# A change to a kernel

A Trainium2 kernel in raw Bass. Each change is traced through the code before it is run; then its result is given, and at the end why.

## The inputs

From the reference program:

~~~python
kernel_name = 'mk_metaformer_d2_conv_nchw128_r4_e8d652'
~~~

The reference program's inputs, by name, type and shape:

~~~text
x: float32 [8, 32, 64, 64]
L0_conv_w1_real: float32 [32, 32, 32, 32]
L0_conv_w1_imag: float32 [32, 32, 32, 32]
L0_conv_w2_real: float32 [32, 32, 32, 32]
L0_conv_w2_imag: float32 [32, 32, 32, 32]
L0_ffn_gate_w: float32 [16, 32]
L0_ffn_gate_b: float32 [16]
L0_ffn_weight1: float32 [16, 33, 128]
L0_ffn_weight2: float32 [16, 129, 32]
L1_conv_w_d: float32 [32, 32, 9]
L1_conv_b_d: float32 [32]
L1_conv_w_u: float32 [32, 32, 9]
L1_conv_b_u: float32 [32]
L1_conv_w_r: float32 [32, 32, 9]
L1_conv_b_r: float32 [32]
L1_conv_w_l: float32 [32, 32, 9]
L1_conv_b_l: float32 [32]
L1_ffn_gate_w: float32 [16, 32]
L1_ffn_gate_b: float32 [16]
L1_ffn_weight1: float32 [16, 33, 128]
L1_ffn_weight2: float32 [16, 129, 32]
~~~

## The kernel

This version passes the check below. Parts that the changes do not touch are left out, as marked.

~~~python
from contextlib import ExitStack
import numpy as np
import concourse.bass as bass
from concourse import mybir
B, C, H, W = 8, 32, 64, 64
P = 128
BL, BH = P // C, B * C // P
TOK = H * W
KY = W // 2
NE, NHID = 16, 128
Q = 4
HO = H // Q
TAPS = 9
NT = TOK // P
BANK = 512
NW = 4
WRUN = W // NW
HB, MO = B // 2, P // 2
KYC = 4
NCH = KY // KYC
X8 = H // 2 // Q
WCOLS = 2 * X8 * KYC * 2 * C
NF = BH * TOK
LN_C_EPS, LN_T_EPS = (1e-6, 1e-6), 1e-5
MASKED = -3.0e38
F32 = mybir.dt.float32
BF16 = mybir.dt.bfloat16
ALU = mybir.AluOpType
ACT = mybir.ActivationFunctionType
AX_X = mybir.AxisListType.X
def build_kernel(nc, x_in, dft, wspec, conv_w, conv_b, gate_w, gate_b, w1, w2, b2, own, out):
    with ExitStack() as ctx:
        def sb(name, shape, dt=F32):
            return ctx.enter_context(nc.sbuf_tensor(name, shape, dt))
        def sem(name):
            return ctx.enter_context(nc.semaphore(name))
        RA, RB, RCD = sb("RA", [P, NF]), sb("RB", [P, NF]), sb("RCD", [P, 2 * NF])
        RC, RD = RCD[:, 0:NF], RCD[:, NF:2 * NF]
        RE = sb("RE", [P, 3 * WCOLS])
        PS = ctx.enter_context(nc.psum_tensor("PS", [P, 8, BANK], F32))
        dft_sb = sb("dft_sb", [P, 6, P])
        centre, ident, fwd_w, fwd_h, inv_h, inv_w = (dft_sb[:, i, :] for i in range(6))
        own_sb = sb("own_sb", [P, B])
        conv_sb = sb("conv_sb", [P, 4, 3, P])
        convb_sb, negb_sb = sb("convb_sb", [P, 4]), sb("negb_sb", [P, 4])
        gate_sb = sb("gate_sb", [P, 2, BL * NE])
        proj = sb("proj", [P, 2, P + BL * NE])
        gateb_sb = sb("gateb_sb", [P, 2])
        w1_sb = sb("w1_sb", [C + 1, NE, NHID])
        w2_sb, b2_sb = sb("w2_sb", [P, 2, NE, C]), sb("b2_sb", [C, 2, NE])
        eps_sb = sb("eps_sb", [P, 2])
        sums, std, rstd = sb("sums", [P, 256]), sb("std", [P, 256]), sb("rstd", [P, 256])
        cand, top8 = sb("cand", [P, 4 * 8]), sb("top8", [P, 8])
        negmax, expsum, rsum = sb("negmax", [P, 1]), sb("expsum", [P, 1]), sb("rsum", [P, 1])
        ones = sb("ones", [1, C])
        rs_row, rs_rep = sb("rs_row", [1, P]), sb("rs_rep", [C, P])
        pooled = sb("pooled", [C + 1, B, NE])
        hid = sb("hid", [P, NE, B])
        eout = sb("eout", [C, B, NE])
        espread = sb("espread", [P, B, C])
        warm = sb("warm", [P, P], BF16)
        s_x = [sem(f"x_loaded{i}") for i in range(8)]
        s_dft, s_par = sem("dft_loaded"), sem("params_loaded")
# ... lines 64 to 66 left out
        s_set, s_zero = sem("memsets_done"), sem("xb_zeroed")
        s_gp, s_gpc = sem("gate_projected"), sem("gate_copied")
# ... lines 69 to 73 left out
        s_mix, s_ma, s_md = sem("mixed"), sem("mix_drained_act"), sem("mix_drained_dve")
# ... lines 75 to 91 left out
        s_sc, s_ad = sem("scatter_full"), sem("scatter_added")
        s_ff, s_fd = sem("follower_full"), sem("follower_drained")
        s_st, s_cv = sem("state_ready"), sem("conv_ready")
        s_row, s_arc, s_pad = sem("row_fetched"), sem("row_archived"), sem("state_zeroed")
        s_ph = [sem(f"columns_in{j}") for j in range(Q)]
        s_php = [sem(f"columns_in_pool{j}") for j in range(Q)]
        s_co = [sem(f"conv_out{i}") for i in range(NW)]
        s_cop = sem("conv_out_pool")
        s_x3, s_x3d, s_out = sem("conv_added_pool"), sem("conv_added_dve"), sem("stored")
        N_SET, N_PAR = 5, 7
        def blk(region, n):
            return region[:, n * P:(n + 1) * P]
        def banks(b0, nb):
            return PS[:, b0:b0 + nb, :].rearrange("p k c -> p (k c)")
        XB = RB[:, :].rearrange("p (s x z r q b) -> p s x z r q b", s=2, x=X8, z=2 * KYC, r=2, q=Q)
        Z = RCD[:, :].rearrange("p (c x w n) -> p c x w n", c=NCH, x=X8, w=2)
        V = RA[:, :].rearrange("p (c x a r n) -> p c x a r n", c=NCH, x=X8, a=2, r=2)
        V_of_b = RA[:, :].rearrange("p (c m b) -> p c m b", c=NCH, b=B)
        WR = RE[:, :].rearrange("p (s a x y n) -> p s a x y n", s=3, a=2, x=X8, y=KYC)
        imtmp = RE[:, 0:2 * 1024].rearrange("p (s n) -> p s n", s=2)
        square = RE[:, 2 * WCOLS:3 * WCOLS].rearrange("p (s n) -> p s n", s=2)
        LT = RD[:, 0:TOK].rearrange("p (t h n) -> p t h n", h=BH, t=NT)
        L = (RB[:, 0:TOK], RC[:, 0:TOK])
        L2, E = RD[:, 0:TOK], RD[:, TOK:2 * TOK]
        WTOK = RE[:, 0:WCOLS].rearrange("p (t n) -> p t n", t=NT)
        XW = RD.rearrange("p (i b o v) -> p i b o v", i=Q, b=B, o=HO)
        XV = RE[:, 0:NF].rearrange("p (j b o v) -> p j b o v", j=Q, b=B, o=HO)
        XF = RB[:, :].rearrange("p (v j b o) -> p (v j) b o", v=HO, j=Q, b=B)
        CO = RD.rearrange("p (k i w t o) -> p k i w t o", k=NW, i=Q, w=WRUN, t=BH)
        X3 = RA[:, :].rearrange("p (k t i w o) -> p k t i w o", k=NW, t=BH, i=Q, w=WRUN)
        state = RE[:, 2 * WCOLS + 3072:2 * WCOLS + 3072 + 4 * B * (HO + 2)].rearrange(
            "p (s b v) -> p s b v", s=4, b=B)
        rowb = RE[:, NF:NF + 4 * P].rearrange("p (s b v) -> p s b v", s=4, b=B)
        def by_run(ap, k):
            return ap.rearrange("p (o i w) -> p i w o", o=HO, i=Q)[:, :, W - WRUN * (k + 1):W - WRUN * k, :]
        G_T1 = 0
        G_LT = (8, 12)
        LN0, EX0 = (0, 16), (8, 24)
        POOL_GROUPS = (1, 3, 5)
        LNS, EXS = (0, 13), (8, 21)
        def slot(j):
            return banks(2 * (j % 4), 2)
        def wait_drained(eng, j):
            eng.wait_ge(s_da, j // 2 + 1)
            if j >= 1:
                eng.wait_ge(s_dd, (j + 1) // 2)
        def wait_one_drained(eng, j):
            eng.wait_ge(s_dd if j % 2 else s_da, j // 2 + 1)
        def turn_slot(g):
            return banks(2 * (g % 2), 2)
        def dft_slot(g):
            return banks(4 + 2 * (g % 2), 2)
        def f1_pairs(g, i):
            o = RC.rearrange("p (t k r h) -> p t h r k", t=BH, k=KY, r=2)[:, g // 4, 16 * (g % 4):16 * (g % 4) + 16]
            return [(o, i.rearrange("p (h r k) -> p h r k", r=2, k=KY))]
        def t1_pairs(j):
            g = j - G_T1
            return [(RA[:, 1024 * g:1024 * g + 1024], slot(j))]
        def xb_pairs(c, bh):
            pairs = []
            for bl in range(BL):
                for q in range(Q):
                    i = PS[C * bl:C * bl + C, 2 * (c % 2) + bh, :].rearrange("p (z q r x) -> p q z r x", q=Q, r=2, x=X8)
                    o = XB[C * q:C * q + C, c % 2, :, :, :, q, bh * BL + bl].rearrange("p x z r -> p z r x")
                    pairs.append((o, i[:, q]))
            return pairs
        def z_bank(c, k):
            return RCD[:, 2048 * c + BANK * k:2048 * c + BANK * (k + 1)]
        def t2_pairs(c):
            pairs = []
            for bh in range(BH):
                o = RB[:, :].rearrange("p (t k b o) -> p t b k o", t=BH, k=KY, b=BL)[:, bh, :, KYC * c:KYC * c + KYC]
                i = turn_slot(c)[:, BANK * bh:BANK * (bh + 1)].rearrange("p (b y o) -> p b y o", b=BL, y=KYC)
                pairs.append((o, i))
            return pairs
        def if2_pairs(g):
            o = RD.rearrange("p (t h r k) -> p t k r h", t=BH, h=H, r=2)[:, g % 2, 8 * (g // 2):8 * (g // 2) + 8]
            return [(o, dft_slot(g).rearrange("p (k r h) -> p k r h", k=8, r=2))]
        def t3_pairs(g):
            return [(RB[:, 1024 * g:1024 * g + 1024], turn_slot(g))]
        def xw_pairs(g, i):
            i = i.rearrange("p (b o i v) -> p i b o v", b=BL, o=4, i=Q)
            return [(XW[:, k, :, 4 * (g % 4):4 * (g % 4) + 4, :].rearrange("p (b t) o v -> p t b o v", t=BH)[:, g // 4],
                     i[:, k]) for k in range(Q)]
        FED = (5, 9)
        def ln_slot(g):
            return banks(2 * (g % 4), 2)
        def lt_pair(l, j):
            g = j - G_LT[l]
            if l == 0:
                return L[0][:, 1024 * g:1024 * g + 1024], slot(j)
            return by_run(L[1], g), slot(j).rearrange("p (i w o) -> p i w o", i=Q, w=WRUN)
        def part(x, l, g):
            if l == 0:
                return x[:, 1024 * g:1024 * g + 1024]
            return x.rearrange("p (h w) -> p h w", w=W)[:, :, W - WRUN * (g + 1):W - WRUN * g]
        CW = (E, RC[:, TOK:2 * TOK])
        def centred(l, g):
            return RB[:, 1024 * (7 - g):1024 * (8 - g)] if l else RA[:, 1024 * g:1024 * g + 1024]
        def row_count(s, t):
            return 127 * (s // 2) + 63 * (s % 2) + t + 1
        def half_count(s, t, h):
            return 2 * row_count(s, t) - 1 + h
        def state_slot(s, u):
            return (u + 3 * (s % 2)) % 4
        def conv_bank(u, h):
            return PS[:, 2 * h + u % 2, 0:HB * HO].rearrange("p (b v) -> p b v", b=HB)
        def row_at(image, s, q, u):
            if s % 2:
                q, u = HO - 1 - q, Q - 1 - u
            if image is XF:
                return XF[:, bass.ds(Q * q + u, 1)].rearrange("p a b o -> p (a b) o")
            qs = bass.ds(q, 1)
            if image is XW:
                return XW[:, u, :, qs, :].rearrange("p b o v -> p b (o v)")
            return XV[:, u, :, :, qs].rearrange("p b o v -> p b (o v)")
        SRC, DST = (XW, XW, XV, XF), (XW, XW, XF, XF)
        MOVED = (5, 5, 4, 2)
        def on_pool(n, m):
            return m == 3 or (m == 2 and n % 2 == 0)
        def wait_columns(eng, j):
            share = sum(on_pool(j, i) for i in range(Q))
            eng.wait_ge(s_ph[j], 16 * (Q * len(MOVED) - share))
            eng.wait_ge(s_php[j], 16 * share)
        def move_rows(eng, n, mine, sems):
            o1 = HO - sum(MOVED[:n])
            o0 = o1 - MOVED[n]
            eng.wait_ge(s_arc, 63 + 63 - Q * o0)
            for j in range(Q):
                for i in range(Q):
                    if mine(j, i):
                        eng.dma_start(XV[C * i:C * i + C, j, :, o0:o1, :],
                                      XW[C * j:C * j + C, i, :, o0:o1, :]).then_inc(sems[j], 16)
        def move_columns(eng, v0, v1, mine, done):
            k = NW - 1 - v0 // (HO // NW)
            w0 = Q * v0 % WRUN
            eng.wait_ge(s_arc, 3 * 63 + 63 - Q * v0)
            for i in range(Q):
                for bl in range(BL):
                    if mine(i, bl):
                        eng.dma_start(CO[C * bl:C * bl + C, k, i, w0:w0 + Q * (v1 - v0)],
                                      XF[C * i:C * i + C, Q * v0:Q * v1, BH * bl:BH * bl + BH, :]
                                      ).then_inc(done, 16)
        def add_conv(eng, k, bh, done):
            eng.tensor_tensor(X3[:, k, bh], CO[:, k, :, :, bh], by_run(RC[:, TOK * bh:TOK * (bh + 1)], k),
                              ALU.add).then_inc(done, 1)
        block = ctx.enter_context(nc.Block())
        @block.sync
        def _(sp):
            for g in range(8):
                sp.dma_start(RA[:, 1024 * g:1024 * g + 1024], x_in[:, 1024 * g:1024 * g + 1024]).then_inc(s_x[g], 16)
            for c in range(2):
                sp.dma_start(RE[:, WCOLS * c:WCOLS * (c + 1)], wspec[c]).then_inc(s_wc[c], 16)
            for o, i in ((conv_sb, conv_w), (convb_sb, conv_b), (gate_sb, gate_w), (gateb_sb, gate_b),
                         (w2_sb, w2), (b2_sb, b2), (own_sb, own)):
                sp.dma_start(o[:], i).then_inc(s_par, 16)
            sp.dma_start(w1_sb[:], w1[0]).then_inc(s_w1[0], 16)
            for c in range(2, NCH):
                if c == 2:
                    sp.wait_ge(s_sum, 8)
                else:
                    sp.wait_ge(s_mix, 4 * (c - 2))
                sp.dma_start(RE[:, WCOLS * (c % 3):WCOLS * (c % 3 + 1)], wspec[c]).then_inc(s_wc[c % 3], 16)
            sp.wait_ge(s_t0, NCH)
            sp.wait_ge(s_t1, NCH)
            sp.dma_start(RC, x_in).then_inc(s_xr, 16)
            sp.wait_ge(s_h, 1)
            sp.dma_start(w1_sb[:], w1[1]).then_inc(s_w1[1], 16)
            for n in range(len(MOVED)):
                move_rows(sp, n, lambda j, i: n < len(MOVED) - 1 or not on_pool(j, i), s_ph)
            for k in range(3):
                move_columns(sp, 12 - 4 * k, 16 - 4 * k, lambda i, bl: True, s_co[k])
            move_columns(sp, 2, 4, lambda i, bl: True, s_co[3])
            move_columns(sp, 0, 2, lambda i, bl: not on_pool(i, bl), s_co[3])
            for i in range(2 * NW):
                halves = out.rearrange("p (k t a n) -> p k a t n", k=NW, t=BH, a=2)
                done = RA[:, :].rearrange("p (k t a n) -> p k a t n", k=NW, t=BH, a=2)
                sp.wait_ge(s_ad, 16 + 2 * (i + 1))
                sp.dma_start(halves[:, i // 2, i % 2], done[:, i // 2, i % 2]).then_inc(s_out, 16)
            sp.wait_ge(s_out, 16 * 2 * NW)
        @block.gpsimd
        def _(pool):
            pool.memset(RB[:, :], 0.0).then_inc(s_zero, 1)
            def squares(l):
                for g in POOL_GROUPS:
                    pool.wait_ge(s_xc, 8 * l + g + 1)
                    pool.wait_ge(s_sum, EX0[l] + g - 1)
                    xc = centred(l, g)
                    pool.tensor_tensor(square[:, 1, 0:1024], xc, xc, ALU.mult).then_inc(s_sqp, 1)
            squares(0)
            pool.memset(state, 0.0).then_inc(s_pad, 1)
            move_rows(pool, len(MOVED) - 1, on_pool, s_php)
            for k in range(NW - 1):
                pool.wait_ge(s_co[k], 16 * Q * BL)
                for bh in range(BH):
                    add_conv(pool, k, bh, s_x3)
            move_columns(pool, 0, 2, on_pool, s_cop)
            squares(1)
        @block.tensor
        def _(pe):
            def group(j, ins, rhs):
                for n, lhs in enumerate(ins):
                    if rhs is None:
                        m = pe.transpose(blk(slot(j), n), lhs, ident)
                    else:
                        m = pe.matmul(blk(slot(j), n), lhs, rhs, start=True, stop=True)
                m.then_inc(s_full, 1)
            def centre_group(ln, g):
# ... lines 300 to 313 left out
            def norm_tokens(ln, follow):
                def follower(g):
                    pe.wait_ge(s_nrm, 8 * ln + g + 1)
                    follow(g).then_inc(s_ff, 1)
                if ln == 1:
                    follower(0)
                for g in range(2 * ln, 4):
                    centre_group(ln, g)
                for g in range(ln, 8):
                    follower(g)
                    if 1 <= g < 5:
                        centre_group(ln, g + 3)
            def keep_warm(bank, n):
                for _ in range(n):
                    pe.matmul(PS[:, bank, 0:P], warm[:, :], warm[:, :], start=True, stop=True)
            pe.wait_ge(s_set, N_SET)
            keep_warm(7, 42)
            pe.wait_ge(s_dft, 16)
            def dft_w(g):
                for n in range(8):
                    m = pe.matmul(blk(ln_slot(g), n), blk(RD, 8 * g + n), fwd_w, start=True, stop=True)
                return m
            norm_tokens(0, dft_w)
            pe.wait_ge(s_fd, 8)
            pe.wait_ge(s_par, 16 * N_PAR)
            for l in range(2):
                m = pe.matmul(PS[:, 6 + l, 0:BL * NE], centre, gate_sb[:, l, :], start=True, stop=True)
            m.then_inc(s_gp, 1)
            for g in range(8):
                if g == 3:
                    pe.wait_ge(s_gpc, 1)
                if g >= 4:
                    wait_one_drained(pe, G_T1 + g - 4)
# ... lines 347 to 360 left out
            def mix(c):
# ... lines 362 to 364 left out
                for k in range(4):
                    if c >= 1:
                        pe.wait_ge(s_md if k < 2 else s_ma, 2 * (c - 1) + k % 2 + 1)
                    for n in range(8):
                        x, y = divmod(8 * k + n, KYC)
                        for a in range(2):
                            o = PS[64 * a:64 * a + 64, 4 + k, :].rearrange("p (x w y o) -> p x y w o", x=2, w=2, y=KYC)
                            m = pe.matmul(o[:, x % 2, y],
                                          XB[:, c % 2, x, 2 * y + a].rearrange("p r q b -> p (r q b)"),
                                          WR[:, c % 3, a, x, y, :], start=True, stop=True)
                    m.then_inc(s_mix, 1)
            spectrum(0)
            for c in range(NCH):
# ... lines 378 to 395 left out
            def turn(g, ins):
                for n, lhs in enumerate(ins):
                    m = pe.transpose(blk(turn_slot(g), n), lhs, ident)
                m.then_inc(s_tf, 1)
            def turn_spectrum(c):
                pe.wait_ge(s_comb, max(c + 1, NCH - 1))
                if c >= 2:
                    pe.wait_ge(s_td, c - 1)
                turn(c, [V_of_b[:, c, :, b] for b in range(B)])
            def dft_h(g):
                pe.wait_ge(s_td, 2 * (g // 2) + 2)
                if g >= 2:
                    pe.wait_ge(s_dr, g - 1)
                for n in range(8):
                    m = pe.matmul(blk(dft_slot(g), n), blk(RB, KY * (g % 2) + 8 * (g // 2) + n), inv_h,
                                  start=True, stop=True)
                m.then_inc(s_df, 1)
# ... lines 413 to 421 left out
            def turn_image(g):
                if g == 0:
                    pe.wait_ge(s_dr, 7)
                if g == 4:
                    pe.wait_ge(s_dr, 8)
                pe.wait_ge(s_td, 8 + max(g - 1, 0))
                turn(g, [blk(RD, 8 * g + n) for n in range(8)])
            def dft_w_back(g):
                pe.wait_ge(s_td, 8 + g + 1)
                if g < 2:
                    pe.wait_ge(s_dr, 7 + g)
                else:
                    pe.wait_ge(s_res, g - 1)
                for n in range(8):
                    m = pe.matmul(blk(dft_slot(g), n), blk(RB, 8 * g + n), inv_w, start=True, stop=True)
                m.then_inc(s_if1, 1)
            turn_image(0)
            turn_image(1)
            for g in range(8):
                dft_w_back(g)
                if g + 2 < 8:
                    turn_image(g + 2)
            def experts(l):
                if l == 0:
                    pe.wait_ge(s_gpc, 3)
                    pe.wait_ge(s_res, 6)
                    keep_warm(0, 16)
                    pe.wait_ge(s_res, 8)
                if l == 1:
                    pe.wait_ge(s_st, half_count(3, H - 1, 1))
                for g in range(8):
                    if l == 1:
                        if g < 6:
                            pe.wait_ge(s_x3, 2 * (g // 2) + 2)
# ... lines 456 to 474 left out
                def pool_tokens(g):
                    pe.wait_ge(s_wtd, 4 * l + g + 1)
                    for t in range(8 * g, 8 * g + 8):
                        for bh in range(BH):
                            m = pe.matmul(PS[:, 4 + bh, 0:P], blk(centred(l, 2 * (t // 8) + bh), t % 8), WTOK[:, t, :],
                                          start=(t == 0), stop=(t == NT - 1))
                    return m
                for g in range(4):
# ... lines 483 to 490 left out
                    if g == 1:
                        pe.wait_ge(s_rr, l + 1)
                        pe.matmul(PS[0:C, 7, 0:P], ones[:, :], rs_row[:, :], start=True, stop=True).then_inc(s_rb, 1)
                    if g >= 1:
                        pool_tokens(g - 1)
# ... lines 496 to 513 left out
                for k in range(16):
# ... lines 515 to 521 left out
                    pe.matmul(PS[:, 4 + k % 4, :], espread[:, BL * bh:BL * bh + BL, :].rearrange("p b o -> p (b o)"), rhs,
                              start=True, stop=True).then_inc(s_sc, 1)
                    if l == 0 and k in FED:
                        centre_group(1, FED.index(k))
            experts(0)
            def turn_rows(g):
                for n in range(8):
                    bl, hb = divmod(n, 2)
                    m = pe.transpose(blk(ln_slot(g), n), blk(RA, 8 * g + BL * hb + bl), ident)
                return m
            norm_tokens(1, turn_rows)
            pe.wait_ge(s_fd, 16)
            pe.wait_ge(s_pad, 1)
            for s in range(4):
                def step(q, u):
                    for h in range(2):
                        pe.wait_ge(s_st, half_count(s, Q * q + u - 1, h))
                        for d in range(3):
                            prev = state[:, state_slot(s, u - 1), HB * h:HB * (h + 1), d:d + HO]
                            for o in range(2):
                                m = pe.matmul(conv_bank(u, h)[MO * o:MO * (o + 1)],
                                              conv_sb[:, s, d, MO * o:MO * (o + 1)], prev,
                                              start=(d == 0), stop=(d == 2))
                        m.then_inc(s_cv, 1)
                for u in range(1, Q):
                    step(0, u)
                with pe.Fori(1, HO) as q:
                    for u in range(Q):
                        step(q, u)
            experts(1)
        @block.scalar
        def _(act):
            act.dma_start(dft_sb[:], dft).then_inc(s_dft, 16)
            def root(n, first, width, eps):
                act.wait_ge(s_sum, n + 1)
                act.activation(std[:, first:first + width], sums[:, first:first + width], ACT.Sqrt, bias=eps,
                               scale=1.0 / C).then_inc(s_std, 1)
            def norm_tokens(ln, pairs):
                def drain_follower(g):
                    act.wait_ge(s_ff, 8 * ln + g + 1)
                    for o, i in pairs(g, ln_slot(g)):
                        m = act.copy(o, i)
                    m.then_inc(s_fd, 1)
                for g in range(8):
                    if g == 4 - 2 * ln:
                        drain_follower(0)
                    if g >= 4:
                        drain_follower(g - 3)
                    act.wait_ge(s_cen, 8 * ln + g + 1)
                    if LN0[ln] + g >= 2:
                        act.wait_ge(s_sum, LN0[ln] + g - 1)
                    act.activation(square[:, g % 2, 0:1024], ln_slot(g), ACT.Square).then_inc(s_sq, 1)
                    if ln == 1 and g < 2:
                        root(LN0[1] + g, 32 * g, 32, eps_sb[:, 0:1])
                    elif g >= 1 + 2 * ln:
                        root(LN0[ln] + g - 1, 32 * (g - 1), 32, eps_sb[:, 0:1])
                root(LN0[ln] + 7, 224, 32, eps_sb[:, 0:1])
                for g in range(5, 8):
                    drain_follower(g)
            def drain(j, pairs):
                act.wait_ge(s_full, j + 1)
                for o, i in pairs(j):
                    m = act.copy(o, i)
                m.then_inc(s_da, 1)
            act.wait_ge(s_set, N_SET)
            norm_tokens(0, f1_pairs)
            for j in range(G_T1, G_T1 + 8, 2):
                drain(j, t1_pairs)
            def spread(c):
                act.wait_ge(s_f2, c + 1)
                if c == 0:
                    act.wait_ge(s_zero, 1)
                if c >= 2:
                    act.wait_ge(s_mix, 4 * (c - 1))
                for o, i in xb_pairs(c, 1):
                    m = act.copy(o, i)
                m.then_inc(s_xba, 1)
            spread(0)
            for c in range(NCH):
                if c + 1 < NCH:
                    spread(c + 1)
                for k in (2, 3):
                    act.wait_ge(s_mix, 4 * c + k + 1)
                    act.copy(z_bank(c, k), PS[:, 4 + k, :]).then_inc(s_ma, 1)
            for c in range(NCH):
# ... lines 607 to 610 left out
            for first, pairs in ((0, t2_pairs), (8, t3_pairs)):
                for g in range(8):
                    act.wait_ge(s_tf, first + g + 1)
                    for o, i in pairs(g):
                        m = act.copy(o, i)
                    m.then_inc(s_td, 1)
            def experts(l):
                for g in range(8):
                    act.wait_ge(s_pr, 8 * l + g + 1)
                    xc = PS[:, 4 * (g % 2):4 * (g % 2) + 4, 0:384].rearrange("p k (j n) -> p k j n", j=2)[:, :, :, 0:P]
                    t0, bh = 8 * (g // 2), g % 2
                    raw = PS[:, 4 * (g % 2):4 * (g % 2) + 4, 0:384].rearrange("p k (j n) -> p k j n", j=2)[:, :, :, P:]
                    act.copy(LT[:, t0:t0 + 8, bh, :].rearrange("p (k j) n -> p k j n", j=2), raw)
                    if g not in POOL_GROUPS:
                        act.wait_ge(s_sum, EX0[l] + g - 1)
                        act.activation(square[:, g % 2, 0:1024].rearrange("p (k j n) -> p k j n", k=4, j=2), xc,
                                       ACT.Square).then_inc(s_sq, 1)
                    act.copy(centred(l, g).rearrange("p (k j n) -> p k j n", k=4, j=2), xc).then_inc(s_xc, 1)
                    if g >= 1:
                        root(EX0[l] + g - 1, 32 * (g - 1), 32, eps_sb[:, 1:2])
                root(EX0[l] + 7, 224, 32, eps_sb[:, 1:2])
                for j in range(G_LT[l], G_LT[l] + 4):
                    act.wait_ge(s_full, j + 1)
                    o, i = lt_pair(l, j)
                    act.activation(o, i, ACT.Identity, bias=gateb_sb[:, l:l + 1]).then_inc(s_ld, 1)
                act.wait_ge(s_nm, l + 1)
                act.activation(E, L[l], ACT.Exp, bias=negmax[:, :], accum_out=expsum[:, :]).then_inc(s_exp, 1)
                if l == 1:
                    for k in range(NW):
                        act.wait_ge(s_msk, 4 + k + 1)
                        act.copy(CW[1][:, 1024 * k:1024 * k + 1024].rearrange("p (i w o) -> p i w o", i=Q, w=WRUN),
                                 by_run(E, k)).then_inc(s_ord, 1)
                act.wait_ge(s_rt, l + 1)
                act.copy(rs_row[:, :], PS[0:1, 6, 0:P]).then_inc(s_rr, 1)
                act.wait_ge(s_rb, l + 1)
                act.copy(rs_rep[:, :], PS[0:C, 7, 0:P]).then_inc(s_rp, 1)
                act.wait_ge(s_h, l + 1)
                act.activation(hid[:, :, :].rearrange("p e b -> p (e b)"), PS[:, 6, 0:P], ACT.Gelu).then_inc(s_g, 1)
            act.wait_ge(s_par, 16 * N_PAR)
            experts(0)
            norm_tokens(1, xw_pairs)
            for s in range(4):
                def fetch(s, q, u):
                    act.activation(rowb[:, u], row_at(SRC[s], s, q, u), ACT.Identity,
                                   bias=convb_sb[:, s:s + 1]).then_inc(s_row, 1)
                def archive(q, u):
                    act.copy(row_at(DST[s], s, q, u), state[:, state_slot(s, u), :, 1:1 + HO]).then_inc(s_arc, 1)
                def step(q, u):
                    act.wait_ge(s_st, half_count(s, Q * q + u, 1))
                    fetch(s, q + (u + 2) // Q, (u + 2) % Q)
                    archive(q, u)
                def last(u):
                    act.wait_ge(s_st, half_count(s, H - Q + u, 1))
                    archive(HO - 1, u)
                if s == 0:
                    act.wait_ge(s_fd, 16)
# ... lines 667 to 688 left out
                    fetch(s + 1, 0, 2)
            experts(1)
        @block.vector
        def _(dve):
            dve.memset(eps_sb[:, 0:1], LN_C_EPS[0]).then_inc(s_set, 1)
            dve.memset(eps_sb[:, 1:2], LN_T_EPS).then_inc(s_set, 1)
            dve.memset(ones[:, :], 1.0).then_inc(s_set, 1)
            dve.memset(pooled[C:C + 1, :, :], 1.0).then_inc(s_set, 1)
            dve.memset(warm[:, :], 0.0).then_inc(s_set, 1)
            def norm_tokens(ln):
                def total(g):
                    dve.wait_ge(s_sq, LNS[ln] + g + 1)
                    dve.tensor_reduce(sums[:, 32 * g:32 * g + 32],
                                      square[:, g % 2, 0:1024].rearrange("p (a c) -> p a c", c=C), AX_X,
                                      ALU.add).then_inc(s_sum, 1)
                def norm(g):
                    r = rstd[:, 32 * g:32 * g + 32]
                    dve.wait_ge(s_std, LN0[ln] + g + 1)
                    dve.reciprocal(r, std[:, 32 * g:32 * g + 32]).then_inc(s_rec, 1)
                    dve.wait_ge(s_rec, LN0[ln] + g + 1)
                    if ln == 0:
                        m = dve.tensor_tensor(RD[:, 1024 * g:1024 * g + 1024].rearrange("p (a c) -> p a c", c=C),
                                              ln_slot(g).rearrange("p (a c) -> p a c", c=C),
                                              r.unsqueeze(2).to_broadcast([P, 32, C]), ALU.mult)
                    else:
                        for hb in range(2):
                            k = slice(BANK * hb, BANK * (hb + 1))
                            m = dve.tensor_tensor(
                                RA[:, 1024 * g:1024 * g + 1024][:, k].rearrange("p (b j c) -> p j b c", b=BL, j=Q),
                                ln_slot(g)[:, k].rearrange("p (j b c) -> p j b c", b=BL, j=Q),
                                r[:, 16 * hb:16 * hb + 16].rearrange("p (j b) -> p j b", b=BL).unsqueeze(3)
                                .to_broadcast([P, Q, BL, C]), ALU.mult)
                    m.then_inc(s_nrm, 1)
                def add_experts(first, last):
                    for k in range(first, last):
                        x2 = RC[:, BANK * k:BANK * (k + 1)]
                        dve.wait_ge(s_sc, k + 1)
                        dve.tensor_tensor(x2, PS[:, 4 + k % 4, :], x2, ALU.add).then_inc(s_ad, 1)
                if ln == 0:
                    total(0)
                    total(1)
                    norm(0)
                    total(2)
                    norm(1)
                    total(3)
                    norm(2)
                else:
                    add_experts(0, FED[0] + 1)
                    total(0)
                    add_experts(FED[0] + 1, FED[1] + 1)
                    norm(0)
                    total(1)
                    add_experts(FED[1] + 1, 16)
                    norm(1)
                    total(2)
                    total(3)
                    norm(2)
                for g in range(3, 8):
                    if g < 7:
                        total(g + 1)
                    norm(g)
            def drain(j, pairs):
                dve.wait_ge(s_full, j + 1)
                for o, i in pairs(j):
                    m = dve.tensor_copy(o, i)
                m.then_inc(s_dd, 1)
            norm_tokens(0)
            dve.wait_ge(s_gp, 1)
            dve.tensor_copy(proj[:, :, P:], PS[:, 6:8, 0:BL * NE]).then_inc(s_gpc, 1)
            for j in range(G_T1 + 1, G_T1 + 8, 2):
                drain(j, t1_pairs)
            def spread(c):
                dve.wait_ge(s_f2, c + 1)
                if c == 0:
                    dve.wait_ge(s_zero, 1)
                if c >= 2:
                    dve.wait_ge(s_mix, 4 * (c - 1))
                for o, i in xb_pairs(c, 0):
                    m = dve.tensor_copy(o, i)
                m.then_inc(s_xbd, 1)
            spread(0)
            for c in range(NCH):
                if c + 1 < NCH:
                    spread(c + 1)
                for k in (0, 1):
                    dve.wait_ge(s_mix, 4 * c + k + 1)
                    dve.tensor_copy(z_bank(c, k), PS[:, 4 + k, :]).then_inc(s_md, 1)
            dve.tensor_scalar(negb_sb[:, :], convb_sb[:, :], -1.0, None, ALU.mult).then_inc(s_gpc, 1)
            dve.tensor_copy(proj[:, :, 0:P], centre.unsqueeze(1).to_broadcast([P, 2, P])).then_inc(s_gpc, 1)
            for c in range(NCH):
                dve.wait_ge(s_t0, c + 1)
                dve.wait_ge(s_tmp, c + 1)
                by_re = banks(4 * (c % 2), 2).rearrange("p (x a r n) -> p x a r n", x=X8, a=2, r=2)
                by_im = imtmp[:, c % 2, :].rearrange("p (x a r n) -> p x a r n", x=X8, a=2, r=2)
                dve.tensor_tensor(V[:, c, :, :, 0, :], by_re[:, :, :, 0, :], by_im[:, :, :, 1, :], ALU.subtract)
                dve.tensor_tensor(V[:, c, :, :, 1, :], by_re[:, :, :, 1, :], by_im[:, :, :, 0, :],
                                  ALU.add).then_inc(s_comb, 1)
# ... lines 786 to 795 left out
            def experts(l):
                def total(g):
                    if g in POOL_GROUPS:
                        dve.wait_ge(s_sqp, 3 * l + g // 2 + 1)
                    else:
                        dve.wait_ge(s_sq, EXS[l] + (g + 1) // 2 + 1)
                    dve.tensor_reduce(sums[:, 32 * g:32 * g + 32],
                                      square[:, g % 2, 0:1024].rearrange("p (a c) -> p a c", c=C), AX_X,
                                      ALU.add).then_inc(s_sum, 1)
                def scale(g):
                    t0, bh = 8 * (g // 2), g % 2
                    r = rstd[:, :].rearrange("p (t h b) -> p h t b", h=BH, b=BL)[:, bh, t0:t0 + 8, :]
                    dve.wait_ge(s_std, EX0[l] + g + 1)
                    dve.reciprocal(r, std[:, 32 * g:32 * g + 32].rearrange("p (t b) -> p t b", b=BL)
                                   ).then_inc(s_rec, 1)
                    dve.wait_ge(s_rec, EX0[l] + g + 1)
                    lt = LT[:, t0:t0 + 8, bh, :].rearrange("p t (b e) -> p t b e", e=NE)
                    dve.tensor_tensor(lt, lt, r.unsqueeze(3).to_broadcast([P, 8, BL, NE]), ALU.mult).then_inc(s_lg, 1)
                total(0)
                if l == 1:
# ... lines 816 to 830 left out
                dve.wait_ge(s_mx, l + 1)
                dve.tensor_scalar(negmax[:, :], top8[:, 0:1], -1.0, None, ALU.mult).then_inc(s_nm, 1)
                dve.match_replace(L2, top8[:, :], L[l], MASKED).then_inc(s_rep, 1)
                dve.wait_ge(s_exp, l + 1)
                dve.reciprocal(rsum[:, :], expsum[:, :]).then_inc(s_rs, 1)
                dve.wait_ge(s_rep, l + 1)
                def mask(g):
                    left, chosen = (part(x, l, g) for x in (L2, E))
                    dve.scalar_tensor_tensor(out=chosen, in0=left, scalar=MASKED / 2, in1=chosen,
                                             op0=ALU.is_le, op1=ALU.mult).then_inc(s_msk, 1)
                def weigh(g):
                    dve.wait_ge(s_wt, 4 * l + g + 1)
                    dve.tensor_tensor(WTOK[:, 8 * g:8 * g + 8, :].rearrange("p t (b e) -> p (t b) e", e=NE),
                                      banks(2 * (g % 2), 2).rearrange("p (a e) -> p a e", e=NE),
                                      rstd[:, 64 * g:64 * g + 64].unsqueeze(2).to_broadcast([P, 64, NE]),
                                      ALU.mult).then_inc(s_wtd, 1)
                mask(0)
                mask(1)
# ... lines 849 to 871 left out
                dve.scalar_tensor_tensor(out=espread[:, :, :],
                                         in0=PS[:, 4, 0:C].unsqueeze(1).to_broadcast([P, B, C]),
                                         scalar=rsum[:, :], in1=own_sb[:, :].unsqueeze(2).to_broadcast([P, B, C]),
                                         op0=ALU.mult, op1=ALU.mult).then_inc(s_os, 1)
                if l == 1:
                    for k in range(16):
# ... lines 878 to 883 left out
            for s in range(4):
                if s % 2 == 0:
# ... lines 886 to 890 left out
                    for h in range(2):
                        k = slice(HB * h, HB * (h + 1))
                        dve.tensor_copy(state[:, 0, k, 1:1 + HO], row_at(SRC[s], s, 0, 0)[:, k, :]).then_inc(s_st, 1)
                def step(q, u):
                    dve.wait_ge(s_row, 63 * s + Q * q + u)
                    for h in range(2):
                        k = slice(HB * h, HB * (h + 1))
                        dve.wait_ge(s_cv, 2 * (63 * s + Q * q + u - 1) + h + 1)
                        dve.scalar_tensor_tensor(out=state[:, state_slot(s, u), k, 1:1 + HO], in0=conv_bank(u, h),
                                                 scalar=negb_sb[:, s:s + 1], in1=rowb[:, u, k],
                                                 op0=ALU.max, op1=ALU.add).then_inc(s_st, 1)
                for u in range(1, Q):
                    step(0, u)
                with dve.Fori(1, HO) as q:
                    for u in range(Q):
                        step(q, u)
            experts(1)
def dft_tables():
    f = np.float64
    centre = np.eye(P, dtype=f) - np.kron(np.eye(BL), np.full((C, C), 1.0 / C))
    w, ky = np.arange(W), np.arange(KY)
    a = 2 * np.pi * np.outer(w, ky) / W
    fwd_w = np.kron(np.eye(2), np.concatenate([np.cos(a), -np.sin(a)], 1) / W)
    h, kx = np.arange(H), np.arange(H)
    a = 2 * np.pi * np.outer(h, kx) / H
    c, s = np.cos(a), np.sin(a)
    full = np.array([[c, -s], [s, c]]) / H
# ... lines 918 to 926 left out
def banded(w):
    m = np.zeros((Q, C, 3, Q, C), w.dtype)
    for d in range(3):
        for i in range(Q):
            for j in range(Q):
                k = Q * (d - 1) + i - j + TAPS // 2
                if 0 <= k < TAPS:
                    m[i, :, d, j, :] = w[:, :, k].T
    return m.reshape(P, 3, P)
def kernel(**inputs):
    import concourse.bacc as bacc
    from concourse.bass_utils import run_bass_kernel_spmd
    a = {k: np.asarray(v) for k, v in inputs.items()}
    x = a["x"].reshape(BH, BL, C, TOK).transpose(1, 2, 0, 3).reshape(P, NF)
    ws = np.stack([np.stack([a[f"L0_conv_w{n}_{p}"] for p in ("real", "imag")]) for n in (1, 2)])
    ws = ws.reshape(2, 2, C, C, Q, X8, NCH, KYC).transpose(6, 4, 2, 0, 5, 7, 1, 3).reshape(NCH, P, WCOLS)
    conv_w = np.stack([banded(a[f"L1_conv_w_{s}"]) for s in "durl"], 1)
    conv_b = np.stack([np.tile(a[f"L1_conv_b_{s}"], Q) for s in "durl"], 1)
    gate = np.zeros((BL, C, 2, BL, NE), np.float32)
    for l in range(2):
        for b in range(BL):
            gate[b, :, l, b, :] = a[f"L{l}_ffn_gate_w"].T
    gate_b = np.stack([np.tile(a[f"L{l}_ffn_gate_b"], B) for l in range(2)], 1)
    w1 = np.stack([a[f"L{l}_ffn_weight1"].transpose(1, 0, 2) for l in range(2)])
    w2 = np.stack([a[f"L{l}_ffn_weight2"][:, :NHID].transpose(1, 0, 2) for l in range(2)], 1)
    b2 = np.stack([a[f"L{l}_ffn_weight2"][:, NHID].T for l in range(2)], 1)
    own = np.repeat(np.eye(B, dtype=np.float32), NE, 0)
    arrays = {"x_in": x, "dft": dft_tables(), "wspec": ws, "conv_w": conv_w, "conv_b": conv_b,
              "gate_w": gate.reshape(P, 2, BL * NE), "gate_b": gate_b, "w1": w1, "w2": w2, "b2": b2, "own": own}
    arrays = {k: np.ascontiguousarray(v) for k, v in arrays.items()}
    nc = bacc.Bacc("TRN2", target_bir_lowering=False, num_devices=1)
    args = [nc.dram_tensor(k, v.shape, F32, kind="ExternalInput").ap() for k, v in arrays.items()]
    args.append(nc.dram_tensor("out", (P, NF), F32, kind="ExternalOutput").ap())
# ... lines 960 to 965 left out
~~~

## The check

Each version is built for the chip and then run in the instruction-level simulator with its race detector on. The run must end, and the outputs must be finite and agree with the reference within bounds. A version can fail by a data race, a semaphore race, a deadlock, NaN or inf, wrong values, a read of memory that it has not written, or a refusal by the build. The simulator fills memory that was never written with NaN and refuses most reads of bytes that still belong to an earlier tile.

## Change 1, to the kernel above

~~~diff
--- before.py
+++ after.py
@@ -42,7 +42,7 @@
         centre, ident, fwd_w, fwd_h, inv_h, inv_w = (dft_sb[:, i, :] for i in range(6))
         own_sb = sb("own_sb", [P, B])
         conv_sb = sb("conv_sb", [P, 4, 3, P])
-        convb_sb, negb_sb = sb("convb_sb", [P, 4]), sb("negb_sb", [P, 4])
+        biasT, ones_bf = sb("biasT", [P, 4, P], BF16), sb("ones_bf", [P, HB * HO], BF16)
         gate_sb = sb("gate_sb", [P, 2, BL * NE])
         proj = sb("proj", [P, 2, P + BL * NE])
         gateb_sb = sb("gateb_sb", [P, 2])
@@ -98,7 +98,8 @@
         s_co = [sem(f"conv_out{i}") for i in range(NW)]
         s_cop = sem("conv_out_pool")
         s_x3, s_x3d, s_out = sem("conv_added_pool"), sem("conv_added_dve"), sem("stored")
-        N_SET, N_PAR = 5, 7
+        s_bz, s_brow, s_split = sem("bias_rows_zeroed"), sem("bias_rows_loaded"), sem("bias_split")
+        N_SET, N_PAR = 6, 6
         def blk(region, n):
             return region[:, n * P:(n + 1) * P]
         def banks(b0, nb):
@@ -121,6 +122,8 @@
         X3 = RA[:, :].rearrange("p (k t i w o) -> p k t i w o", k=NW, t=BH, i=Q, w=WRUN)
         state = RE[:, 2 * WCOLS + 3072:2 * WCOLS + 3072 + 4 * B * (HO + 2)].rearrange(
             "p (s b v) -> p s b v", s=4, b=B)
+        brow = RE[:, NF:NF + 4 * P].rearrange("p (s n) -> p s n", s=4)
+        rest = RE[:, NF + 4 * P:NF + 8 * P].rearrange("p (s n) -> p s n", s=4)
         rowb = RE[:, NF:NF + 4 * P].rearrange("p (s b v) -> p s b v", s=4, b=B)
         def by_run(ap, k):
             return ap.rearrange("p (o i w) -> p i w o", o=HO, i=Q)[:, :, W - WRUN * (k + 1):W - WRUN * k, :]
@@ -242,7 +245,7 @@
                 sp.dma_start(RA[:, 1024 * g:1024 * g + 1024], x_in[:, 1024 * g:1024 * g + 1024]).then_inc(s_x[g], 16)
             for c in range(2):
                 sp.dma_start(RE[:, WCOLS * c:WCOLS * (c + 1)], wspec[c]).then_inc(s_wc[c], 16)
-            for o, i in ((conv_sb, conv_w), (convb_sb, conv_b), (gate_sb, gate_w), (gateb_sb, gate_b),
+            for o, i in ((conv_sb, conv_w), (gate_sb, gate_w), (gateb_sb, gate_b),
                          (w2_sb, w2), (b2_sb, b2), (own_sb, own)):
                 sp.dma_start(o[:], i).then_inc(s_par, 16)
             sp.dma_start(w1_sb[:], w1[0]).then_inc(s_w1[0], 16)
@@ -255,6 +258,9 @@
             sp.wait_ge(s_t0, NCH)
             sp.wait_ge(s_t1, NCH)
             sp.dma_start(RC, x_in).then_inc(s_xr, 16)
+            sp.wait_ge(s_bz, 1)
+            for p in (0, 2 * C, 3 * C):
+                sp.dma_start(brow[p:p + 1], conv_b).then_inc(s_brow, 16)
             sp.wait_ge(s_h, 1)
             sp.dma_start(w1_sb[:], w1[1]).then_inc(s_w1[1], 16)
             for n in range(len(MOVED)):
@@ -278,6 +284,20 @@
                     pool.wait_ge(s_sum, EX0[l] + g - 1)
                     xc = centred(l, g)
                     pool.tensor_tensor(square[:, 1, 0:1024], xc, xc, ALU.mult).then_inc(s_sqp, 1)
+            def split_bias():
+                pool.wait_ge(s_mix, 4 * 6)
+                pool.memset(brow, 0.0).then_inc(s_bz, 1)
+                pool.wait_ge(s_brow, 16 * 3)
+                pool.tensor_copy(biasT[:, :, :], brow).then_inc(s_split, 1)
+                pool.wait_ge(s_split, 1)
+                pool.tensor_tensor(rest, brow, biasT[:, :, :], ALU.subtract).then_inc(s_split, 1)
+                pool.wait_ge(s_split, 2)
+                pool.tensor_copy(biasT[2 * C:P], rest[2 * C:P]).then_inc(s_split, 1)
+                pool.wait_ge(s_split, 3)
+                pool.tensor_tensor(brow[3 * C:P], rest[3 * C:P], biasT[3 * C:P], ALU.subtract).then_inc(s_split, 1)
+                pool.wait_ge(s_split, 4)
+                pool.tensor_copy(biasT[3 * C:P], brow[3 * C:P]).then_inc(s_split, 1)
+            split_bias()
             squares(0)
             pool.memset(state, 0.0).then_inc(s_pad, 1)
             move_rows(pool, len(MOVED) - 1, on_pool, s_php)
@@ -443,7 +463,7 @@
                     turn_image(g + 2)
             def experts(l):
                 if l == 0:
-                    pe.wait_ge(s_gpc, 3)
+                    pe.wait_ge(s_gpc, 2)
                     pe.wait_ge(s_res, 6)
                     keep_warm(0, 16)
                     pe.wait_ge(s_res, 8)
@@ -532,16 +552,20 @@
             norm_tokens(1, turn_rows)
             pe.wait_ge(s_fd, 16)
             pe.wait_ge(s_pad, 1)
+            pe.wait_ge(s_split, 5)
             for s in range(4):
                 def step(q, u):
                     for h in range(2):
+                        for o in range(2):
+                            pe.matmul(conv_bank(u, h)[MO * o:MO * (o + 1)], biasT[:, s, MO * o:MO * (o + 1)],
+                                      ones_bf[:, :], start=True, stop=False)
                         pe.wait_ge(s_st, half_count(s, Q * q + u - 1, h))
                         for d in range(3):
                             prev = state[:, state_slot(s, u - 1), HB * h:HB * (h + 1), d:d + HO]
                             for o in range(2):
                                 m = pe.matmul(conv_bank(u, h)[MO * o:MO * (o + 1)],
                                               conv_sb[:, s, d, MO * o:MO * (o + 1)], prev,
-                                              start=(d == 0), stop=(d == 2))
+                                              start=False, stop=(d == 2))
                         m.then_inc(s_cv, 1)
                 for u in range(1, Q):
                     step(0, u)
@@ -647,12 +671,12 @@
                 act.wait_ge(s_h, l + 1)
                 act.activation(hid[:, :, :].rearrange("p e b -> p (e b)"), PS[:, 6, 0:P], ACT.Gelu).then_inc(s_g, 1)
             act.wait_ge(s_par, 16 * N_PAR)
+            act.wait_ge(s_split, 5)
             experts(0)
             norm_tokens(1, xw_pairs)
             for s in range(4):
                 def fetch(s, q, u):
-                    act.activation(rowb[:, u], row_at(SRC[s], s, q, u), ACT.Identity,
-                                   bias=convb_sb[:, s:s + 1]).then_inc(s_row, 1)
+                    act.activation(rowb[:, u], row_at(SRC[s], s, q, u), ACT.Identity).then_inc(s_row, 1)
                 def archive(q, u):
                     act.copy(row_at(DST[s], s, q, u), state[:, state_slot(s, u), :, 1:1 + HO]).then_inc(s_arc, 1)
                 def step(q, u):
@@ -695,6 +719,7 @@
             dve.memset(ones[:, :], 1.0).then_inc(s_set, 1)
             dve.memset(pooled[C:C + 1, :, :], 1.0).then_inc(s_set, 1)
             dve.memset(warm[:, :], 0.0).then_inc(s_set, 1)
+            dve.memset(ones_bf[:, :], 1.0).then_inc(s_set, 1)
             def norm_tokens(ln):
                 def total(g):
                     dve.wait_ge(s_sq, LNS[ln] + g + 1)
@@ -773,7 +798,6 @@
                 for k in (0, 1):
                     dve.wait_ge(s_mix, 4 * c + k + 1)
                     dve.tensor_copy(z_bank(c, k), PS[:, 4 + k, :]).then_inc(s_md, 1)
-            dve.tensor_scalar(negb_sb[:, :], convb_sb[:, :], -1.0, None, ALU.mult).then_inc(s_gpc, 1)
             dve.tensor_copy(proj[:, :, 0:P], centre.unsqueeze(1).to_broadcast([P, 2, P])).then_inc(s_gpc, 1)
             for c in range(NCH):
                 dve.wait_ge(s_t0, c + 1)
@@ -897,7 +921,7 @@
                         k = slice(HB * h, HB * (h + 1))
                         dve.wait_ge(s_cv, 2 * (63 * s + Q * q + u - 1) + h + 1)
                         dve.scalar_tensor_tensor(out=state[:, state_slot(s, u), k, 1:1 + HO], in0=conv_bank(u, h),
-                                                 scalar=negb_sb[:, s:s + 1], in1=rowb[:, u, k],
+                                                 scalar=0.0, in1=rowb[:, u, k],
                                                  op0=ALU.max, op1=ALU.add).then_inc(s_st, 1)
                 for u in range(1, Q):
                     step(0, u)
@@ -941,7 +965,7 @@
     ws = np.stack([np.stack([a[f"L0_conv_w{n}_{p}"] for p in ("real", "imag")]) for n in (1, 2)])
     ws = ws.reshape(2, 2, C, C, Q, X8, NCH, KYC).transpose(6, 4, 2, 0, 5, 7, 1, 3).reshape(NCH, P, WCOLS)
     conv_w = np.stack([banded(a[f"L1_conv_w_{s}"]) for s in "durl"], 1)
-    conv_b = np.stack([np.tile(a[f"L1_conv_b_{s}"], Q) for s in "durl"], 1)
+    conv_b = np.stack([np.tile(a[f"L1_conv_b_{s}"], Q) for s in "durl"], 0)[None]
     gate = np.zeros((BL, C, 2, BL, NE), np.float32)
     for l in range(2):
         for b in range(BL):
~~~

### Trace

1. The hunks in order.
   - `convb_sb`/`negb_sb` go; `biasT` [128,4,128] BF16 and `ones_bf` [128,64] BF16 come.
   - Semaphores `s_bz`, `s_brow`, `s_split` are added; `N_SET` 5→6, `N_PAR` 7→6.
   - Views `brow` (RE columns 8192..8703) and `rest` (8704..9215).
   - SP drops the `convb_sb` load and adds a wait on `s_bz` and three row DMAs into `brow`.
   - Pool gains `split_bias()` before `squares(0)`.
   - PE waits for `s_gpc` 2 instead of 3.
   - PE waits for `s_split` 5; each half step gets two bias matmuls ahead of its `s_st` wait, and the convolution matmuls use `start=False`.
   - ACT waits for `s_split` 5; `fetch` loses its bias.
   - DVE memsets `ones_bf`; the `negb_sb` product goes; the scalar becomes 0.0.
   - Host: `conv_b` becomes (1,4,128).

2. Space. RA, RB, RCD and RE take 32768+32768+65536+49152 = 180224 bytes. The rest: dft 3072, own 32, conv 6144, biasT 1024, ones_bf 128, gate 512, proj 1536, gateb 8, w1 8192, w2 4096, b2 128, eps 8, three statistics buffers 3072, cand 128, top8 32, three singles 12, ones 128, rs_row, rs_rep, pooled, hid and eout 2560, espread 1024, warm 256, which is 32092. The total is 212316 against about 208 KiB. Rounding the small tensors to 32 bytes adds 132, and it still fits.

3. Counts. DVE now has six `s_set` increments. The SP parameter list has six entries. `s_gpc` gets one from the gate copy and one from the `proj` centre copy, so 2 is the full count. All three agree with their waits.

4. Does `brow` overwrite live data? `square[:, 0, 0:1024]` is RE 8192..9215 and wspec slot 2 is RE 8192..12287. Slot 2 carries chunks 2 and 5, with no chunk 8. `pool.wait_ge(s_mix, 4 * 6)` means chunks 0..5 are mixed. The layer norm 0 readers of `square` finished before SP's `s_sum` 8 wait, ahead of the chunk 2 load. The next writers, ACT squares in `experts(0)` and later `rowb`, follow `act.wait_ge(s_split, 5)`. These bytes are ordered.

5. Bias split. The memset increments `s_bz`; SP then loads partitions 0, 64 and 96; Pool waits for 48, the full sum of three DMAs. Copy gives bf16 of b in those rows and zeros elsewhere. `rest` = b − high. Partitions 64..127 take bf16(rest). On 96..127, `brow` = rest − middle and its bf16 goes to `biasT`. Row 0 holds high, row 64 middle, row 96 low, so a product with ones sums them to about b. Each stage waits for `s_split` 1, 2, 3, 4. Starts at 64 and 96 are on quadrant edges, all operands are SBUF, and every byte is written before it is read.

6. Can SP and Pool lock? SP issues the RC reload before `wait_ge(s_bz, 1)`. For its `s_bz` increment Pool needs only `s_mix` 24, which PE and the drains produce without Pool's new work. SP's `s_t0`/`s_t1` waits also come before Pool's squares are needed. No cycle appears in the printed lines.

7. Operand shapes. The bias output is [64,4,16] while `ones_bf` is [128,64]. `mix` already pairs an output [64,2,32] with a [128,64] moving operand, and 64 elements match here. Both bias operands are bf16.

8. Accumulation. Bias `start=True` for o=0 clears quadrants 0 and 1 of the bank, o=1 clears 2 and 3. The Trainium skill's PSUM page gives the cleared zone as bank × quadrants written. The following `start=False` matmuls therefore add to b. Algebra: max(conv, −b)+x+b equals max(conv+b, 0)+x, so values hold if the bank is undisturbed.

9. Is the bank free when the bias goes in ahead of the `s_st` wait? Inside a scan, row n uses bank 2h+n%2, last read by DVE for row n−2. PE at row n−1, half h, waited for `half_count(s, n-2, h)`. For s=0, row 33, h=0: row 32 waited for 2·32−1 = 63, state row 31 half 0 written, so bank 1 was read. Row 2 uses bank 0 first, and row 1 of scan 0 follows `s_fd` 16. These are ordered.

10. Now the boundary from scan 0 to scan 1. Row 63 is u=3: half 0 in bank 1, half 1 in bank 3. PE's last waits are `half_count(0, 62, 0)` = 125 and `half_count(0, 62, 1)` = 126. Next comes `step(0, 1)` with s=1: its first instruction is the bias matmul into `conv_bank(1, 0)` = PS bank 1, `start=True`. The wait `half_count(1, 0, 0)` = 2·64−1 = 127 stands after it.

11. What does 127 mean? It is DVE's increment for scan 0 row 63 half 0, whose `in0=conv_bank(u, h)` reads bank 1. DVE may begin that read once `s_cv` reaches 2·62+1 = 125. PE at that time holds only `s_st` 126, issued before that read. PE waits for nothing else between: the scan loop is printed whole. The former code waited 127 before touching bank 1. Half 1 is alike: after waiting 127, bias into bank 3 precedes the wait for 128, the read of bank 3. The same holds at later boundaries.

12. Consequence: a PE write and a DVE read of the same bank and quadrants are unordered. That skill page also says the hardware does not arbitrate such a pair. If PE wins, row 63 holds only the bias; the race exists whichever arrives first.

13. The new ACT path: `fetch` without bias and DVE scalar 0.0 are plain forms. Left-out lines (ACT 667–688, DVE 886–890) sit on other engines and cannot insert a PE wait.

14. Weighing: setup, splitting and inner rows close; the scan boundary does not. The forecast is a data race on PSUM bank 1 at the start of scan 1, present on every schedule because no edge exists; wrong values would only be its possible outcome.

Verdict before the run: it fails with a data race (chance of passing: 4 in 100).

### Result

The version failed with a data race.

~~~text
PsumBankConflict: PSUM bank conflict (core 0): DVE READ(PS) and the earlier PE WRITE(PS) both use PSUM bank 1, partitions 0-31, and nothing orders them: the earlier instruction is PE instruction #2822 and engine DVE is only synchronized with PE instructions through #2813.
Prior Instruction I-2528 :  PE Matmult out=[dt.float32@PS_set+512:[[4096, 64], [1, 64]]] in=[dt.bfloat16@ones_bf_set:[[64, 128], [1, 64]], dt.bfloat16@biasT_set+128:[[512, 128], [1, 64]]] start_tensor_calc=True stop_tensor_calc=False tile_size=(128, 64) tile_position=(0, 0) 
Current Instruction I-5012 : DVE TensorScalarPtr wait:S[conv_ready]>=R[DVE_tmp_5009] out=[dt.float32@RE_set+11697:[[12288, 128], [18, 4], [1, 16]]] in=[dt.float32@PS_set+512:[[4096, 128], [1, 64]], 0, dt.float32@RE_set+8576:[[12288, 128], [1, 64]]] op0=AluOpType.max reverse0=False op1=AluOpType.add reverse1=False apply_transpose=False is_tensor_scalar_addr=False is_scalar_tensor_tensor=True is_tensor_tensor_scan=False negate_second_output=False  update:S[state_ready]++1
~~~

## Trying a fix

Steps 10 and 11 found it. PE Matmult I-2528 writes PS+512, bank 1, from `biasT` offset +128, scan 1's first half; DVE I-5012, writing RE+11697 (state slot 3, half 0), still reads that bank for row 63. A boundary wait before the bias is needed.

~~~diff
--- before.py
+++ after.py
@@ -555,4 +555,6 @@
             pe.wait_ge(s_split, 5)
             for s in range(4):
+                if s >= 1:
+                    pe.wait_ge(s_st, half_count(s - 1, H - 1, 1))
                 def step(q, u):
                     for h in range(2):
~~~

Before scans 1, 2 and 3, PE now waits for 128, 254 and 382, the last row's second half, so DVE has read banks 1 and 3. DVE needs only `s_cv` increments that PE has already issued, so no deadlock follows. Inside a scan, the wait of row n-1 already covers the bank of row n, and the bias stays ahead there. Values, which the race may have hidden, remain the main risk; three bf16 parts should suffice. Chance of passing: 88 in 100.

The patched version passed the check.

The pass bears out the boundary wait in the simulator; the patched version was not run on a chip. The patch cures the fault and keeps the early bias within scans. Half 0 needs only 127, 253 and 381, so it waits for one increment more and gives up that overlap. "DVE needs only `s_cv` increments" is false: `step` also waits for ACT's `s_row`. No other printed place needs mending.

## Why change 1 failed

The deciding rule is in the Trainium skill's PSUM page: a TensorE write and a VectorE read of one bank and quadrant must be ordered. Before the change, the `s_st` wait stood ahead of the first matmul of each half step, so every write into the bank, at a scan's first row too, followed DVE's last read of it. By that page a chip can be harmed too: such a collision raises an error and can return wrong data (not run).

The trace in hindsight. The forecast of a data race was right, and steps 10 and 11 decided it.

Step 12 is false in "row 63 holds only the bias". If PE's write landed whole before the read, DVE would form the maximum of scan 1's bias and 0.0, plus `rowb`. Step 11's "The same holds at later boundaries" is too wide. At the start of scan 2, half 0 waits for 255, which comes after 254, the increment of scan 1's row 63 half 1. The bias into bank 3 is therefore ordered there, and only the half 0 bias races.

On recount, 212316 bytes, `s_mix` 24, and 63 for row 33 hold.

The pass of the patched version bears out, in the simulator, the space, the operand shapes, the bias split and the SP–Pool waits. Step 6 leaned partly on left-out lines for the `s_t0` and `s_t1` producers. Step 13 rightly needed none of the unseen ACT and DVE lines to judge the PE waits.

To carry over. When a PSUM write is hoisted above a semaphore wait in a ping-pong loop, check the first trip after each outer boundary, where bank parity can repeat (row 63, then row 1) and the earlier wait no longer covers the last read.
